# A change to a kernel

A Trainium2 kernel in raw Bass. Each change is traced through the code before it is run; then its result is given, and at the end why.

## The inputs

From the reference program:

~~~python
kernel_name = 'mk_flamingo_gated_d1_seqx_r2_0164e8'
~~~

The reference program's inputs, by name, type and shape:

~~~text
x: float32 [4, 2048, 512]
ctx_768: float32 [4, 77, 384]
g_xattn: float32 [1]
g_ffn: float32 [1]
L0_xattn_Wq: float32 [512, 1024]
L0_xattn_Wk: float32 [384, 1024]
L0_xattn_Wv: float32 [384, 1024]
L0_xattn_Wo: float32 [1024, 512]
L0_xattn_bo: float32 [512]
L0_ffn_W: float32 [8, 512, 512]
L0_ffn_b: float32 [8, 512]
L0_ffn_logits: float32 [8]
L0_ffn_u: float32 [8]
~~~

## The kernel

This version passes the check below. Parts that the changes do not touch are left out, as marked.

~~~python
from contextlib import ExitStack
import concourse.bass as bass
from concourse import mybir
ALU = mybir.AluOpType
ACT = mybir.ActivationFunctionType
AX = mybir.AxisListType
F32 = mybir.dt.float32
F16 = mybir.dt.float16
U32 = mybir.dt.uint32
P = 128
HEADS = 16
DH = 64
# ... lines 13 to 18 left out
def flamingo_layer(nc, x, ctx_in, g_xattn, g_ffn, wq, wk, wv, wo, bo, ffn_w, ffn_b, logits, u, out):
    B, SQ, D = x.shape
    _, J, CD = ctx_in.shape
    ID = HEADS * DH
    HJ = HEADS * J
    NOPS = ffn_w.shape[0]
    KT = D // P
    CT = CD // P
    HP = ID // P
    BJ = B * J
    JS = J - 1
    HS = HEADS * JS
    BS = B * JS
# ... lines 32 to 43 left out
    FOURS = HP // 2
    assert BODY == (MAIN + 1) * P and TAIL % 2 == 0 and TAIL + TH <= P
    HB = 512 // J
    BANKS = [(h, min(h + HB, HEADS)) for h in range(0, HEADS, HB)]
    NT = B * NQ
    RING = 2 * B
    FIRST = 6
    LOOPS = (NT - 2 - FIRST) // RING
    HD = D // 2
    PAIRS = NT // 2 - 1
    PRODUCTS = 7
    assert B == 4 and D == 512 and len(BANKS) == 3 and (NT - 2 - FIRST) % RING == 0
    with ExitStack() as stack:
# ... lines 57 to 60 left out
        class Carve:
            def __init__(self, base):
                self.base, self.at = base, 0
            def take(self, words):
                self.at += words
                return self.base[:, self.at - words:self.at]
        A_WORDS = B * HJ
        fold_area = sb("fold_area", [P, KT * A_WORDS])
        a_split = [fold_area[:, k * A_WORDS:k * A_WORDS + B * HS].bitcast(F16).rearrange("p (s b n) -> p s b n", s=2, b=B) for k in range(KT)]
        c = Carve(fold_area)
        wo_raw = c.take(HP * D).rearrange("p (h n) -> p h n", h=HP)
        assert c.at <= A_WORDS
        c.at = A_WORDS
        wv_raw = c.take(CT * ID).rearrange("p (k n) -> p k n", k=CT)
        ctx_raw = c.take(B * CD)[0:J, :].rearrange("p (b n) -> p b n", b=B)
        assert c.at <= 2 * A_WORDS
        c.at = 2 * A_WORDS
        wk_raw = c.take(CT * ID).rearrange("p (k n) -> p k n", k=CT)
        ctxT = c.take(CT * BJ).rearrange("p (k n) -> p k n", k=CT)
        ctxT_from_last = c.take(CT * BS).rearrange("p (k n) -> p k n", k=CT)
        assert c.at <= 3 * A_WORDS
        c.at = 3 * A_WORDS
        wq_raw = c.take(KT * ID).rearrange("p (k n) -> p k n", k=KT)
        assert c.at <= 4 * A_WORDS
        MAIN_WORDS = B * 2 * MAIN * D // 2
        vw_area = sb("vw_area", [P, MAIN_WORDS + KT * B * SIDE // 2])
        vw = vw_area[:, 0:MAIN_WORDS].bitcast(F16).rearrange("p (b s c n) -> p b s c n", b=B, s=2, c=MAIN)
        vw_side = vw_area[:, MAIN_WORDS:].bitcast(F16).rearrange("p (t b c n) -> p t b c n", t=KT, b=B, c=4)
        assert KT * B * SIDE // 2 <= MAIN_WORDS // B
        sides = vw_area[:, (B - 1) * MAIN_WORDS // B:MAIN_WORDS].bitcast(F16).rearrange("p (t b n) -> p t b n", t=KT, b=B)
        work = sb("work", [P, 16592])
# ... lines 92 to 98 stand in the diff
        bo_split = xT.bitcast(F16).rearrange("p (s n) -> p s n", s=2)
        xT = xT.bitcast(F16).rearrange("p (s k n) -> p s k n", s=2, k=KT)
        room_b = c.take(D)
        xs = c.take(D).bitcast(F16).rearrange("p (s n) -> p s n", s=2)
        folds = c.at
        probs = c.take(HJ)
        xn_late = at(folds - HD, D)
        ps = c.take(KEYS // 2).bitcast(F16)
        pT = c.take(KEYS // 2).bitcast(F16).rearrange("p (c n) -> p c n", n=P)
        wf_split = c.take(PRODUCTS * D).bitcast(F16).rearrange("p (m s k n) -> p m s k n", m=PRODUCTS, s=2, k=2)
        x2T_at = c.at
        x2T = c.take(PRODUCTS * HD).bitcast(F16)
        x2s = c.take(D).bitcast(F16)
        room_a = c.take(D)
        room_c = c.take(HD)
# ... lines 114 to 120 stand in the diff
        lone_stage = [c.take(D).bitcast(F16).rearrange("p (s n) -> p s n", s=2) for _ in range(2)]
        lone_turned = [c.take(D).bitcast(F16).rearrange("p (s j k n) -> p s j k n", s=2, j=2, k=2) for _ in range(2)]
        corner_raw = c.take(D).rearrange("p (k n) -> p k n", k=2)
        corner_split = c.take(D).bitcast(F16).rearrange("p (s k n) -> p s k n", s=2, k=2)
        last_group = c.take(HD).bitcast(F16).rearrange("p (s n) -> p s n", s=2)
        wf_raw = at(x2T_at, KT * D).rearrange("p (k n) -> p k n", k=KT)
        wf_quarter = [[wf_raw[:, 2 * r:2 * r + 2, n * HD:(n + 1) * HD] for n in range(2)] for r in range(2)]
        wf_sum = [room.rearrange("p (k n) -> p k n", k=2) for room in (xr[:, RING - 2, :], xr[:, RING - 1, :], room_b)]
        c = Carve(work)
        c.at = folds
# ... lines 131 to 139 stand in the diff
        pick_area = sb("pick_area", [P, 88])
        pick, pick_idx = pick_area[0:1, 0:80], pick_area[0:1, 80:88].bitcast(U32)
        cst = sb("cst", [P, 32])
# ... lines 143 to 181 left out
        wf_hi, wf_lo = sem("wf_hi"), sem("wf_lo")
        a_done, a_hi, a_lo = sem("a_done"), sem("a_hi"), sem("a_lo")
        v_folded, vw_hi, vw_lo = sem("v_folded"), sem("vw_hi"), sem("vw_lo")
        side_done, side_staged, side_hi, side_lo, side_turned = (
            sem("side_done"), sem("side_staged"), sem("side_hi"), sem("side_lo"), sem("side_turned"))
        v_staged, v_stage_hi, v_stage_lo = sem("v_staged"), sem("v_stage_hi"), sem("v_stage_lo")
        k_staged, k_stage_hi, k_stage_lo = sem("k_staged"), sem("k_stage_hi"), sem("k_stage_lo")
# ... lines 189 to 192 left out
        wf_again, wf_summed = sem("wf_again"), sem("wf_summed")
        x_loaded = [sem(f"x_loaded{r}") for r in range(RING)]
        turn_due = sem("turn_due")
        out_stored = [sem(f"out_stored{r}") for r in range(RING)]
        x_stats, x_var, ve1_ready, x_rstd, xn_ready = (
            sem("x_stats"), sem("x_var"), sem("ve1_ready"), sem("x_rstd"), sem("xn_ready"))
        x_hi, x_lo, xT_turned = sem("x_hi"), sem("x_lo"), sem("xT_turned")
        s_done, mx_ready, nmx_ready, exp_done = sem("s_done"), sem("mx_ready"), sem("nmx_ready"), sem("exp_done")
        last_zeroed = sem("last_zeroed")
        rsum_ready, p_ready, p_hi, p_lo, pT_turned, pad_zeroed = (
            sem("rsum_ready"), sem("p_ready"), sem("p_hi"), sem("p_lo"), sem("pT_turned"), sem("pad_zeroed"))
# ... lines 204 to 213 left out
        def tile(o, m, lag):
            return o + (m + lag) // RING, (m + lag) % RING
        def valid(o):
            return not isinstance(o, int) or 0 <= o < NT // RING
        def nth(o, m, per=1):
            return o * (RING * per) + m * per
        def nth_pair(o, m, per=1):
            return o * (RING // 2 * per) + m // 2 * per
        def number(o, m):
            return o * RING + m if isinstance(o, int) else None
        def is_tile(o, m, *n):
            return number(o, m) in n
        def positive(o, m, back):
            return not isinstance(o, int) or o * RING + m - back >= 0
        def paired(o, m):
            return not isinstance(o, int) or 0 <= o * RING + m < 2 * PAIRS
# ... lines 230 to 236 left out
        def group_stage(g, last=False):
            if last:
                return last_group
            return x2s[:, 0:2 * (HD if g == 3 else D)].rearrange("p (s n) -> p s n", s=2)
        def operand(i):
            g, j = ((0, 0), (0, 1), (2, 0), (1, 0), (3, 0), (1, 1), (2, 1))[i]
            return group_place(g)[:, :, j]
        def lone_bank(n, half):
            return banks[:, 2 * (n - 2 * PAIRS) + half, 0:HD]
        AS_LOADED, AS_SUMMED = (0, 1, 6), (4, 3, 2, 5)
        def xn_place(o, m):
            return room_b if is_tile(o, m, 0, 1) else xn_late
        def xT_place(o, m):
            return xT_second if is_tile(o, m, 1) else xT
# ... lines 251 to 257 stand in the diff
            return pT_last if is_tile(o, m, NT - 1) else pT
        def s_bank(m, k):
            h0, h1 = BANKS[k]
            return banks[:, (3 * m + k) % S_BANKS, HB * JS - (h1 - h0) * JS:HB * JS]
        def s_heads(m, k):
            h0, h1 = BANKS[k]
            cols = banks[:, (3 * m + k) % S_BANKS, HB * JS - (h1 - h0) * JS:HB * JS + h1 - h0]
            return cols.rearrange("p (j h) -> p h j", h=h1 - h0)
        def steps(eng, step):
            for n in range(FIRST):
                step(0, n)
            with eng.Fori(0, LOOPS) as o:
                for n in range(RING):
                    step(*tile(o, FIRST, n))
            for n in range(FIRST + LOOPS * RING, NT + 2):
                step(*tile(0, 0, n))
        UNITS = KT * HP
        VALUES = B * FOURS
        ROUND = [0, 4, 6, 2]
        STAGED_VALUES = [3, 6, 9, 12, 14]
        STAGED_KEYS = [3, 7, 11, 15, 19, 23, 30]
        V_GROUPS = [(0, 2), (2, 4), (4, 6), (6, 7), (7, 8)]
        PROJECT, REMAINDER, VALUE, SPREAD, TURN, KEY, PASS = range(7)
        VISITS = [(PROJECT, 0), (PROJECT, 1), (PROJECT, 2), (REMAINDER, 0), (VALUE, 0), (PROJECT, 3), (REMAINDER, 1), (VALUE, 1),
                  (SPREAD, 0), (TURN, 0), (REMAINDER, 2), (VALUE, 2), (REMAINDER, 3), (KEY, 0), (KEY, 1), (VALUE, 3), (TURN, 1),
                  (PASS, 0), (KEY, 2), (KEY, 3), (VALUE, 4), (PASS, 1), (KEY, 4), (KEY, 5), (VALUE, 5), (TURN, 2), (KEY, 6), (KEY, 7), (VALUE, 6),
                  (KEY, 8), (KEY, 9), (VALUE, 7), (TURN, 3), (KEY, 10), (KEY, 11), (VALUE, 8), (KEY, 12), (KEY, 13), (VALUE, 9),
                  (KEY, 14), (KEY, 15)]
        for n in range(10, VALUES):
            VISITS += [(VALUE, n)] + [(KEY, v) for v in (16 + (n - 10) * 8 // 6, 17 + (n - 10) * 8 // 6) if v < 16 + (n - 9) * 8 // 6]
        VISITS += [(KEY, v) for v in range(UNITS - HP, UNITS)]
        assert [n for kind, n in VISITS if kind == KEY] == list(range(UNITS))
        assert sorted(ROUND[VISITS.index((KEY, v)) % len(ROUND)] for v in (UNITS - HP, UNITS - HP + 1)) == [0, 2]
        def place_of(kind, n=0):
            return VISITS.index((kind, n))
        def pair_of(kind, n=0):
# ... lines 294 to 298 left out
        def key_unit(v):
            return (1 + v % 2, v // 2) if v < 2 * HP else ((v // HP + 1) % KT, v % HP)
        def staged(n):
            return n in STAGED_VALUES
        def staged_before(n):
            return sum(m < n for m in STAGED_VALUES)
        def key_staged(v):
            return v in STAGED_KEYS
        def key_staged_before(v):
            return sum(key_staged(n) for n in range(v))
        def highs_after(n):
            return n + 1 - staged_before(n + 1)
        def key_highs_after(v):
            return v + 1 - key_staged_before(v + 1)
        def pair_banks(first):
            return banks[:, first:first + 2, 0:BS].rearrange("p e (b j) -> p b j e", b=B)
# ... lines 315 to 318 left out
        def pair_of_heads(k, s, h):
            n = [h0 <= 2 * h < h1 for h0, h1 in BANKS].index(True)
            h0, h1 = BANKS[n]
# ... lines 322 to 325 left out
        def probs_of(h0, h1):
            first = (h0 * J - BANKS[2][0] * J) % HJ
# ... lines 328 to 334 left out
        def low(lo, value, scale, hi):
            return nc.vector.scalar_tensor_tensor(out=lo, in0=value, scalar=scale, in1=hi, op0=ALU.mult, op1=ALU.subtract)
        @block.sync
        def _(sp):
# ... lines 339 to 347 left out
            sp.dma_start(room_b, bo.rearrange("(a n) -> a n", a=1).to_broadcast([P, D])).then_inc(bo_loaded, 16)
            for n in range(4):
                rows = slice(n * HP // 4, (n + 1) * HP // 4)
# ... lines 351 to 355 left out
            op = sp.value_load(pick_idx[0:1, 0:1], min_val=0, max_val=NOPS - 1)
            sp.dma_start(wf_raw, ffn_w[bass.ds(op, 1), :, :].rearrange("o (k p) n -> p (o k) n", p=P)).then_inc(wf_loaded, 16)
# ... lines 358 to 364 stand in the diff
            def turn_x(o1, m1):
                due(x_lo, nth(o1, m1) + 1)
                if positive(o1, m1, 1) and not is_tile(o1, m1, 1):
                    due(s_done, nth(o1, m1, len(BANKS)))
                sp.dma_start_transpose(xT_place(o1, m1).rearrange("p s k n -> p (s k) n"),
                                       xs.rearrange("p s n -> p (s n)")).then_inc(xT_turned, 16)
            def load_x(ol, ml):
                if positive(ol, ml, RING):
                    sp.wait_ge(out_stored[ml], nth(ol, 0, 16) // RING if isinstance(ol, int) else ol * 16)
                if is_tile(ol, ml, RING - 1):
                    sp.wait_ge(xT_turned, 32)
                batch, rows = rows_of(ol, ml)
                sp.dma_start(xr[:, ml, :], x[batch, rows, :]).then_inc(x_loaded[ml], 16)
# ... lines 378 to 381 left out
            for t in range(KT):
                sp.wait_ge(side_lo, 4 * (t + 1))
# ... lines 384 to 386 left out
            sp.wait_ge(side_turned, 16 * KT)
            for b in range(B):
# ... lines 389 to 403 stand in the diff
                    ended = tile(o, m, -6)
                    if valid(ended[0]) and paired(*ended) and not is_tile(o, m, NT):
                        store_pair(*ended)
                    pair = tile(o, m, -4)
                    if valid(pair[0]) and paired(*pair):
# ... lines 409 to 412 left out
                    for lag in (2, 3):
                        ol, ml = tile(o, m, lag)
                        if valid(ol):
                            load_x(ol, ml)
                    if valid(o1) and not is_tile(o, m, 0):
                        turn_x(o1, m1)
                    if is_tile(o, m, NT):
                        turn_lone(NT - 2)
                    if valid(pair[0]) and paired(*pair):
                        due(x2_lo, nth_pair(*pair, GROUPS) + 4)
                        turn_group(3, is_tile(o, m, NT))
                else:
                    pair = tile(o, m, -3)
                    if valid(pair[0]) and paired(*pair):
# ... lines 427 to 430 left out
                    if valid(o1):
                        turn_x(o1, m1)
                    if valid(pair[0]) and paired(*pair):
# ... lines 434 to 437 left out
                if is_tile(o, m, NT - 1):
                    sp.wait_ge(s_done, len(BANKS) * NT)
                    sp.dma_start(corner_raw, ffn_w[bass.ds(op, 1), 0:HD, HD:D].rearrange("o (k p) n -> p (o k) n", p=P)).then_inc(corner_loaded, 16)
                if valid(o):
                    turned = probs_place(o, m)
# ... lines 443 to 449 stand in the diff
                    if early:
                        for s, half_ready in enumerate((p_hi, p_lo)):
# ... lines 452 to 455 left out
                    if early:
                        sp.dma_start_transpose(turned[:, EARLY:NC, :], ps[:, EARLY * P:LOW]).then_inc(pT_parts[2], 16)
                    due(p_lo, nth(o, m, 4) + 4)
                    start = NC + EARLY if early else 0
# ... lines 460 to 467 left out
            def store_pair(o, m):
                sp.wait_ge(f_added, nth_pair(o, m, PRODUCTS) + PRODUCTS)
                for half in range(2):
                    batch, rows = rows_of(o, m + half)
                    sp.dma_start(out[batch, rows, :], xr[:, m + half, :]).then_inc(out_stored[m + half], 16)
# ... lines 473 to 478 left out
            def store_lone(n):
                o, m = tile(0, 0, n)
                batch, rows = rows_of(o, m)
                if n == NT - 1:
                    for half in range(2):
                        cols = slice(half * HD, (half + 1) * HD)
                        sp.wait_ge(out_ready, 2 * (n - 2 * PAIRS) + half + 1)
                        sp.dma_start(out[batch, rows, cols], xr[:, m, cols]).then_inc(out_stored[m], 16)
                else:
                    sp.wait_ge(out_ready, 2 * (n - 2 * PAIRS) + 2)
                    sp.dma_start(out[batch, rows, :], xr[:, m, :]).then_inc(out_stored[m], 16)
            steps(sp, step)
            for r in range(RING):
                sp.wait_ge(out_stored[r], 16 * (NT // RING) + (16 if r == (NT - 1) % RING else 0))
        @block.gpsimd
        def _(pool):
# ... lines 495 to 511 left out
            for b in range(B):
                keys = ctxT[:, :, b * J:(b + 1) * J]
                pool.wait_ge(ctxT_copied, b + 1)
                nc.gpsimd.tensor_tensor(ctxT_from_last[:, :, b * JS:(b + 1) * JS], keys[:, :, 0:JS], keys[:, :, JS:J].to_broadcast([P, CT, JS]),
                                        ALU.subtract).then_inc(ctxT_shifted, 1)
            nc.gpsimd.memset(sides.rearrange("p t b (s n) -> p (t b s) n", s=2)[:, :, 2 * P - (P - TAIL - TH):2 * P], 0.0).then_inc(pads_set, 1)
            def side_split(t):
# ... lines 519 to 522 left out
                nc.gpsimd.tensor_tensor(side[:, :, 2 * P:3 * P], value[:, :, 0:P], side[:, :, 0:P], ALU.subtract).then_inc(side_lo, 1)
                for n, at in enumerate((P + TAIL, 3 * P + TAIL)):
                    half = slice(P + n * TH, P + (n + 1) * TH)
                    nc.gpsimd.tensor_tensor(side[:, :, at:at + TH], value[:, :, half], side[:, :, half], ALU.subtract).then_inc(side_lo, 1)
                nc.gpsimd.tensor_copy(side[:, :, 3 * P:3 * P + TAIL], side[:, :, P:P + TAIL]).then_inc(side_lo, 1)
            def value_split(n):
# ... lines 529 to 533 left out
                nc.gpsimd.tensor_tensor(value_chunks(n, 1), value, value_chunks(n, 0), ALU.subtract).then_inc(v_stage_lo, 1)
            def key_split(v):
                k, h = key_unit(v)
                n = key_staged_before(v)
# ... lines 538 to 541 left out
                nc.gpsimd.tensor_tensor(pair_of_heads(k, 1, h), value, pair_of_heads(k, 0, h), ALU.subtract).then_inc(k_stage_lo, 1)
            for kind, n in VISITS:
                if kind == REMAINDER:
                    side_split(n)
                if kind == VALUE and staged(n):
                    value_split(n)
                if kind == KEY and key_staged(n):
# ... lines 549 to 574 stand in the diff
                if valid(o2):
                    pool.wait_ge(x2_var, nth(o2, m2) + 1)
                    nc.gpsimd.tensor_tensor(ve2, mv2[:, 1:2], eps, ALU.add).then_inc(ve2_ready, 1)
                    pool.wait_ge(ve2_ready, nth(o2, m2) + 1)
                    nc.gpsimd.tensor_tensor(rstd2, ve2, neg_half, ALU.pow).then_inc(x2_rstd, 1)
                if valid(o2):
                    pool.wait_ge(x2n_ready, nth(o2, m2) + 1)
                if valid(o2) and m % 2 == 1 and paired(o2, m2):
                    pair = nth_pair(o2, m2, GROUPS)
                    left, right = slice(0, HD), slice(HD, D)
# ... lines 585 to 588 left out
                    nc.gpsimd.tensor_tensor(room_b[:, left], room_a[:, left], room_b[:, left], ALU.subtract).then_inc(x2_summed, 1)
                    pool.wait_ge(x2_summed, pair + 2)
                    pool.wait_ge(x2_lo, pair + 1)
                    nc.gpsimd.tensor_tensor(room_a[:, left], room_c, room_a[:, left], ALU.subtract).then_inc(x2_summed, 1)
                    pool.wait_ge(x2_summed, pair + 3)
                    nc.gpsimd.tensor_tensor(room_a[:, right], room_a[:, right], room_a[:, left], ALU.subtract).then_inc(x2_summed, 1)
                if valid(o2):
                    if is_tile(o2, m2, 0):
                        pool.wait_ge(bias_ready, 1)
                    if is_tile(o2, m2, NT - 2, NT - 1):
                        pool.wait_ge(x2_lone_lo, number(o2, m2) - 2 * PAIRS + 1)
# ... lines 600 to 607 stand in the diff
            for b in range(B):
                act.wait_ge(ctxT_done, b + 1)
                nc.scalar.copy(ctxT[:, :, b * J:(b + 1) * J],
# ... lines 611 to 621 left out
            def x_normalized(o1, m1):
                act.wait_ge(x_rstd, nth(o1, m1, 2) + 2)
                if not is_tile(o1, m1, 0, 1):
                    act.wait_ge(xT_turned, nth(o1, m1, 16))
                    act.wait_ge(p_lo, nth(o1, m1, 4) - 4)
                nc.scalar.activation(xn_place(o1, m1), xr[:, m1, :], ACT.Identity, bias=nm1, scale=rstd1).then_inc(xn_ready, 1)
            def x_high(o1, m1):
                act.wait_ge(xn_ready, nth(o1, m1) + 1)
                if positive(o1, m1, 1):
                    act.wait_ge(xT_turned, nth(o1, m1, 16))
                nc.scalar.activation(xs[:, 0, :], xn_place(o1, m1), ACT.Copy, scale=2.0 ** XN_BITS).then_inc(x_hi, 1)
            for h0, h1 in V_GROUPS:
                act.wait_ge(v_done, h1)
                nc.scalar.copy(vT[:, h0:h1, :], banks[:, h0:h1, 0:BJ]).then_inc(v_copied, 1)
            def copy_k(n):
                act.wait_ge(k_done, 2 * n + 2)
                nc.scalar.copy(kT[:, 2 * n:2 * n + 2, :],
                               banks[:, pair_of(PROJECT, n):pair_of(PROJECT, n) + 2, 0:BS]).then_inc(k_copied, 1)
# ... lines 640 to 642 left out
            nc.scalar.activation(vT[:, 5:HP, :], vT[:, 5:HP, :], ACT.Copy, scale=scale_v).then_inc(v_scaled_end, 1)
            def side_copied(t):
# ... lines 645 to 647 left out
                if t >= 2:
                    act.wait_ge(side_lo, 4 * (t - 1))
                for e in range(2):
                    place = side_stage[t % 2].rearrange("p b (i e m) -> p b i e m", i=FOURS, e=2)[:, :, :, e, :]
                    value = banks[:, pair_of(REMAINDER, t) + e, 0:B * HP * REST].rearrange("p (b i m) -> p b i m", b=B, i=FOURS)
                    nc.scalar.copy(place, value).then_inc(side_staged, 1)
            def value_high(n):
                first = pair_of(VALUE, n)
                act.wait_ge(v_folded, 4 * (n + 1))
                if n >= VALUES - FOURS:
                    act.wait_ge(side_turned, 16 * KT)
                if staged(n):
                    m = staged_before(n)
                    if m == 1:
                        act.wait_ge(side_lo, 4 * KT)
                    if m >= 2:
                        act.wait_ge(v_stage_lo, m - 1)
# ... lines 665 to 667 left out
            def key_high(v):
                k, h = key_unit(v)
                first = pair_of(KEY, v)
                act.wait_ge(a_done, 2 * (v + 1))
                if key_staged(v):
                    n = key_staged_before(v)
                    if n >= 2:
                        act.wait_ge(k_stage_lo, n - 1)
                    nc.scalar.copy(k_stage[n % 2], banks[:, first:first + 2, 0:BS]).then_inc(k_staged, 1)
# ... lines 677 to 683 left out
            for kind, n in VISITS:
# ... lines 685 to 690 left out
                if kind == KEY:
                    key_high(n)
                if kind == TURN and n % 2 == 1:
                    copy_q(n)
                if (kind, n) == (VALUE, 2):
# ... lines 696 to 701 stand in the diff
                act.wait_ge(nmx_ready, nth(o, m, len(BANKS)) + k + 1)
                o1, m1 = tile(o, m, 1)
                if k == 2 and valid(o1):
                    act.wait_ge(x_lo, nth(o1, m1) + 1)
# ... lines 706 to 709 left out
            def probs_high(o, m, n):
                h0, h1 = heads_of(PIECES[n])
                act.wait_ge(p_ready, nth(o, m, 2) + n + 1)
                if not positive(o, m, 1):
# ... lines 714 to 722 stand in the diff
                nc.scalar.activation(by_rest(ps[:, MAIN * P + h0 * REST:MAIN * P + h1 * REST]), values[:, :, CORE:J], ACT.Copy,
                                     scale=2.0 ** PROB_BITS).then_inc(p_hi, 1)
            def group_high(g, value, last=False):
                nc.scalar.activation(group_stage(g, last)[:, 0, :], value, ACT.Copy, scale=2.0 ** XN_BITS).then_inc(x2_hi, 1)
            def group_high_of(o, m, g):
# ... lines 728 to 735 left out
                elif g == 1:
# ... lines 737 to 739 left out
                elif g == 2:
# ... lines 741 to 751 left out
            def weights_high(places):
                (b11, b12), (b21, b22) = wf_quarter
                t1, t2, t4 = wf_sum
                act.wait_ge(scale_f_ready, 1)
                act.wait_ge(wf_again, 16)
                for i in places:
                    if i == 4:
                        act.wait_ge(wf_summed, 4)
                    part = (b11, b21, t2, b12, t1, t4, b22)[i]
                    nc.scalar.activation(wf_split[:, i, 0], part, ACT.Copy, scale=scale_f).then_inc(wf_hi, 1)
            def step(o, m):
                o1, m1 = tile(o, m, 1)
                pair = tile(o, m, -4 if m % 2 == 0 else -3)
# ... lines 765 to 777 stand in the diff
                if is_tile(o, m, 2):
                    act.wait_ge(bias_loaded, 16)
                    act.wait_ge(gate_ready, 1)
# ... lines 781 to 787 left out
                if valid(o):
                    exponentials(o, m, 2)
                    probs_high(o, m, 0)
                    probs_high(o, m, 1)
# ... lines 792 to 800 stand in the diff
        def _(dve):
            draw_logits, shifted_logits = pick[0:1, 0:8], pick[0:1, 16:24]
            dve.wait_ge(small_loaded, 32)
            nc.vector.reduce_max(pick[0:1, 34:35], draw_logits, AX.X).then_inc(pick_step, 1)
            dve.wait_ge(pick_step, 1)
            nc.vector.tensor_scalar(shifted_logits, draw_logits, pick[0:1, 34:35], None, ALU.subtract).then_inc(pick_step, 1)
            dve.wait_ge(pick_step, 6)
            nc.vector.tensor_scalar(pick[0:1, 56:64], shifted_logits, pick[0:1, 33:34], None, ALU.subtract).then_inc(pick_step, 1)
            dve.wait_ge(pick_step, 7)
            nc.vector.tensor_tensor(pick[0:1, 64:72], pick[0:1, 56:64], pick[0:1, 48:56], ALU.subtract).then_inc(pick_step, 1)
# ... lines 811 to 819 left out
            def power_of_two(m, bank, at=0):
                dve.wait_ge(amax_spread[m], 1)
                nc.vector.reduce_max(top[:, m:m + 1], banks[:, bank, at:at + P], AX.X).then_inc(pow_step[m], 1)
# ... lines 823 to 827 left out
            def x_moments(o1, m1):
                dve.wait_ge(x_loaded[m1], o1 * 16 + 16)
                nc.vector.bn_stats(bn1, xr[:, m1, :]).then_inc(x_stats, 1)
            def x_variance():
                nc.vector.bn_aggr(mv1, bn1).then_inc(x_var, 1)
            def x_low(o1, m1):
                dve.wait_ge(x_hi, nth(o1, m1) + 1)
                low(xs[:, 1, :], xn_place(o1, m1), 2.0 ** XN_BITS, xs[:, 0, :]).then_inc(x_lo, 1)
            def value_part(n):
                dve.wait_ge(v_copied, n + 1)
                part(VV, n, vT[:, V_GROUPS[n][0]:V_GROUPS[n][1], :])
# ... lines 839 to 842 left out
            for n in range(4):
                dve.wait_ge(wo_loaded[n], 16)
                part(WO, n, wo_raw[:, n * HP // 4:(n + 1) * HP // 4, :])
# ... lines 846 to 871 left out
            for h0, h1 in ((0, 1), (1, 2), (2, 5)):
                nc.vector.tensor_scalar(vT[:, h0:h1, :], vT[:, h0:h1, :], scale_v, None, ALU.mult).then_inc(v_scaled, 1)
            def value_low(n):
# ... lines 875 to 878 left out
                nc.vector.tensor_tensor(value_chunks(n, 1), banks[:, first:first + 2, :], value_chunks(n, 0), ALU.subtract).then_inc(vw_lo, 1)
            def key_low(v):
# ... lines 881 to 884 left out
                if v in (UNITS - HP, UNITS - HP + 1):
                    first = pair_of(KEY, v)
                    nc.vector.memset(banks[:, first:first + 2, HB * JS:HB * J], 0.0).then_inc(last_zeroed, 1)
                nc.vector.tensor_tensor(pair_of_heads(k, 1, h), pair_banks(pair_of(KEY, v)), pair_of_heads(k, 0, h),
                                        ALU.subtract).then_inc(a_lo, 1)
# ... lines 890 to 917 left out
            nc.vector.tensor_tensor(bo_split[0:1, 1, :], room_b[0:1, :], bo_split[0:1, 0, :], ALU.subtract).then_inc(bo_ready, 1)
            for kind, n in VISITS:
                if kind == VALUE:
                    value_low(n)
                if kind == KEY:
# ... lines 923 to 927 left out
                if (kind, n) == (PROJECT, 2):
                    for half in range(2):
                        dve.wait_ge(wq_loaded[half], 16)
                        part(WQ, half, wq_raw[:, half * KT // 2:(half + 1) * KT // 2, :])
# ... lines 932 to 943 left out
                if (kind, n) == (PROJECT, 3):
                    x_moments(0, 0)
                    dve.wait_ge(x_stats, 1)
                    x_variance()
                if (kind, n) == (KEY, 1):
# ... lines 949 to 959 stand in the diff
                dve.wait_ge(s_done, nth(o, m, NB) + k + 1)
                nc.vector.reduce_max(mx[:, h0:h1], s_heads(m, k), AX.X).then_inc(mx_ready, 1)
# ... lines 962 to 970 left out
            def probs_low(o, m, n):
# ... lines 972 to 976 left out
                low(by_core(lo[:, cols]), values[:, :, 0:CORE], 2.0 ** PROB_BITS, by_core(hi[:, cols])).then_inc(p_lo, 1)
                cols = slice(MAIN * P + h0 * REST, MAIN * P + h1 * REST)
                low(by_rest(lo[:, cols]), values[:, :, CORE:J], 2.0 ** PROB_BITS, by_rest(hi[:, cols])).then_inc(p_lo, 1)
            def attention_sum(o, m):
# ... lines 981 to 983 left out
                nc.vector.scalar_tensor_tensor(out=xr[:, m, :], in0=o_ps, scalar=o_scale, in1=xr[:, m, :],
                                               op0=ALU.mult, op1=ALU.add).then_inc(x2_ready, 1)
                dve.wait_ge(x2_ready, nth(o, m) + 1)
                nc.vector.bn_stats(bn2, xr[:, m, :]).then_inc(x2_stats, 1)
            def x2_variance(o, m):
                nc.vector.bn_aggr(mv2, bn2).then_inc(x2_var, 1)
            def x2_normalized(o, m):
# ... lines 991 to 993 left out
                elif positive(o, m, 2):
                    dve.wait_ge(x2_lo, nth_pair(o, m, GROUPS) - (1 if m % 2 == 0 else 2))
                nc.vector.tensor_scalar(room_b if m % 2 else room_a, xr[:, m, :], mv2[:, 0:1], rstd2, ALU.subtract, ALU.mult).then_inc(x2n_ready, 1)
# ... lines 997 to 1006 left out
            def corner_low():
                dve.wait_ge(corner_hi, 1)
                nc.vector.scalar_tensor_tensor(out=corner_split[:, 1], in0=corner_raw, scalar=scale_f, in1=corner_split[:, 0],
                                               op0=ALU.mult, op1=ALU.subtract).then_inc(corner_lo, 1)
            def added(o, m, i):
# ... lines 1012 to 1015 left out
                cols = (slice(0, HD), slice(0, HD), slice(0, HD), slice(HD, D), slice(HD, D), slice(0, HD), slice(HD, D))[i]
                half = xr[:, m + tile_half, cols]
# ... lines 1018 to 1027 left out
            def lone_output(n, half):
                o, m = tile(0, 0, n)
                cols = slice(half * HD, (half + 1) * HD)
                dve.wait_ge(f_lone, 2 * (n - 2 * PAIRS) + half + 1)
# ... lines 1032 to 1037 stand in the diff
                for n, i in enumerate(places):
                    part = (b11, b21, t2, b12, t1, t4, b22)[i]
                    dve.wait_ge(wf_hi, highs + n + 1)
                    nc.vector.scalar_tensor_tensor(out=wf_split[:, i, 1], in0=part, scalar=scale_f, in1=wf_split[:, i, 0],
                                                   op0=ALU.mult, op1=ALU.subtract).then_inc(wf_lo, 1)
# ... lines 1043 to 1067 left out
            def step(o, m):
# ... lines 1069 to 1073 left out
                o1, m1 = tile(o, m, 1)
                on, mn = tile(o, m, 2)
# ... lines 1076 to 1080 left out
                grouped = valid(pair[0]) and paired(*pair)
                multiplied = valid(begun[0]) and paired(*begun)
                if even and valid(ended[0]) and paired(*ended):
                    added(*ended, 6)
                if not even and multiplied:
                    added(*begun, 2)
# ... lines 1087 to 1112 stand in the diff
                if valid(o):
# ... lines 1114 to 1132 stand in the diff
            def split_products(ps, lhs, rhs, first, last, onto=False):
                for n, (l, r) in enumerate(((0, 0), (0, 1), (1, 0))):
                    mm = nc.tensor.matmul(ps, lhs(l), rhs(r), start=first and n == 0, stop=last and n == 2, skip_group_check=onto)
                return mm
            def spread(m, bank, at=0):
                pe.wait_ge(amax_ready[m], 1)
                nc.tensor.transpose(banks[:, bank, at:at + P], amax[:, m:m + 1].to_broadcast([P, P]), ident).then_inc(amax_spread[m], 1)
            def keep_running(count, bank=HP - 1):
# ... lines 1141 to 1151 left out
            for k in range(CT):
                pe.wait_ge(wv_loaded[k], 16)
                for h in range(HP):
                    mm = nc.tensor.matmul(banks[:, h, 0:BJ], wv_raw[:, k, h * P:(h + 1) * P], ctxT[:, k, :],
# ... lines 1156 to 1158 left out
            def keys_of(h):
                if h == 0:
                    pe.wait_ge(ctxT_shifted, B)
                if h % (HP // 2) == 0:
                    pe.wait_ge(wk_loaded[h // (HP // 2)], 16)
                for k in range(CT):
                    mm = nc.tensor.matmul(banks[:, pair_of(PROJECT, h // 2) + h % 2, 0:BS], wk_raw[:, k, h * P:(h + 1) * P], ctxT_from_last[:, k, :],
                                          start=k == 0, stop=k == CT - 1)
                mm.then_inc(k_done, 1)
            def query_turned(n):
# ... lines 1169 to 1171 left out
                for h in (2 * n, 2 * n + 1):
                    for k in range(KT):
# ... lines 1174 to 1176 left out
            def taken_before(place):
# ... lines 1178 to 1188 left out
                elif kind == REMAINDER:
                    pe.wait_ge(side_staged, 2 * (n + 1))
                elif kind == VALUE and staged(n):
                    pe.wait_ge(v_staged, staged_before(n) + 1)
                elif kind == VALUE:
                    pe.wait_ge(vw_lo, highs_after(n))
                elif kind == SPREAD:
                    for m in (KK, WQ, WF):
                        pe.wait_ge(pow_step[m], 1)
                elif kind == TURN:
                    pe.wait_ge(wqT_copied[n % 2], n // 2 + 1)
                elif key_staged(n):
                    pe.wait_ge(k_staged, key_staged_before(n) + 1)
                else:
                    pe.wait_ge(a_lo, key_highs_after(n))
            def remainder(t):
                first = pair_of(REMAINDER, t)
                for h in range(HP):
                    for e in range(2):
# ... lines 1208 to 1211 left out
                        if h == HP - 1:
                            mm.then_inc(side_done, 1)
            def value_unit(n):
                b, four = n // FOURS, n % FOURS
                first = pair_of(VALUE, n)
                for a in range(2):
                    for e in range(2):
                        rows, h = slice(DH * e, DH * e + DH), 2 * four + a
                        nc.tensor.matmul(banks[CORE * a:CORE * (a + 1), first + e, :], vT[rows, h, b * J:b * J + CORE], wo_raw[rows, h, :],
                                         start=True, stop=True).then_inc(v_folded, 1)
            def key_fold(v):
                k, h = key_unit(v)
                for e in range(2):
                    rows = slice(DH * e, DH * e + DH)
                    nc.tensor.matmul(banks[:, pair_of(KEY, v) + e, 0:BS], wqT[rows, h, k * P:(k + 1) * P], kT[rows, h, :],
                                     start=True, stop=True).then_inc(a_done, 1)
            for place, (kind, n) in enumerate(VISITS):
# ... lines 1229 to 1252 left out
                if kind == KEY and n < 2 * HP and n % 4 == 0:
                    pe.wait_ge(wqT_copied[n // 4 % 2], n // 8 + 1)
                if kind == KEY:
                    key_fold(n)
            def bank_folded(n):
                taken = max(v for v in range(UNITS) if pair_of(KEY, v) == n // 2 * 2)
                pe.wait_ge(a_lo, key_highs_after(max(taken, UNITS - HP - 1)))
                pe.wait_ge(k_stage_lo, key_staged_before(UNITS - HP))
                pe.wait_ge(k_staged, key_staged_before(taken + 1))
            def heads_folded(n):
                needed = UNITS - HP + (2, 5, 7)[n]
                pe.wait_ge(a_lo, key_highs_after(needed))
                pe.wait_ge(k_stage_lo, key_staged_before(needed + 1))
            def all_folded():
                pe.wait_ge(a_lo, key_highs_after(UNITS - 1))
                pe.wait_ge(k_stage_lo, key_staged_before(UNITS))
            def scores(o, m):
                pe.wait_ge(xT_turned, nth(o, m, 16) + 16)
                turned = xT_place(o, m)
                for n, (h0, h1) in enumerate(BANKS):
# ... lines 1273 to 1276 left out
                    elif is_tile(o, m, 1) and n == 0:
                        all_folded()
                    elif n == 0:
                        pe.wait_ge(exp_done, nth(o, m, HEADS) - HEADS)
                    else:
                        pe.wait_ge(exp_done, nth(o, m, HEADS) - HEADS + BANKS[n - 1][1])
                    for k in LAST_FOLDED:
                        if is_tile(o, m, 0) and k == LAST_FOLDED[-1]:
                            heads_folded(n)
                        mm = split_products(s_bank(m, n), lambda s: turned[:, s, k, :],
                                            lambda s: a_split[k][:, s, m % B, h0 * JS:h1 * JS], k == LAST_FOLDED[0], k == LAST_FOLDED[-1])
# ... lines 1288 to 1294 stand in the diff
                    pe.wait_ge(pT_turned, nth(o, m, 16) + 16)
                if positive(o, m, 1):
                    pe.wait_ge(x2_ready, nth(o, m))
                else:
                    all_folded()
                    pe.wait_ge(vw_lo, highs_after(VALUES - 1))
                    pe.wait_ge(v_stage_lo, len(STAGED_VALUES))
                    pe.wait_ge(side_turned, 16 * KT)
# ... lines 1303 to 1305 left out
                if early:
# ... lines 1307 to 1309 left out
                    pe.wait_ge(pT_parts[1], turns)
                    for ch in range(EARLY):
                        nc.tensor.matmul(o_ps, turned[:, NC + ch, :], values_of(0, ch), start=False, stop=False)
                    pe.wait_ge(pT_parts[2], turns)
# ... lines 1314 to 1421 left out
~~~

## The check

Each version is built for the chip and then run in the instruction-level simulator with its race detector on. The run must end, and the outputs must be finite and agree with the reference within bounds. A version can fail by a data race, a semaphore race, a deadlock, NaN or inf, wrong values, a read of memory that it has not written, or a refusal by the build. The simulator fills memory that was never written with NaN and refuses most reads of bytes that still belong to an earlier tile.

## Change 1, to the kernel above

~~~diff
--- before.py
+++ after.py
@@ -92,7 +92,7 @@
         def at(start, words):
             return work[:, start:start + words]
         xr = at(0, RING * D).rearrange("p (r n) -> p r n", r=RING)
-        vT = at(D, HP * BJ).rearrange("p (h n) -> p h n", h=HP)
+        vT = at(2 * D, HP * BJ).rearrange("p (h n) -> p h n", h=HP)
         c = Carve(work)
         c.at = RING * D
         xT = c.take(D)
@@ -114,7 +114,6 @@
         bias = c.take(D)
         assert c.at == 16592
         ident = bias[:, 0:P]
-        xT_second = xr[:, RING - 1, :].bitcast(F16).rearrange("p (s k n) -> p s k n", s=2, k=KT)
         pT_last = fold_area[:, 0:KEYS // 2].bitcast(F16).rearrange("p (c n) -> p c n", n=P)
         c = Carve(fold_area)
         c.at = A_WORDS
@@ -131,9 +130,10 @@
         kT = c.take(HP * BS).rearrange("p (h n) -> p h n", h=HP)
         wqT = c.take(HP * D).rearrange("p (h n) -> p h n", h=HP)
         k_stage = [c.take(2 * BS).rearrange("p (e n) -> p e n", e=2),
-                   at(D + HP * BJ, 2 * BS).rearrange("p (e n) -> p e n", e=2)]
-        assert c.at <= x2T_at and D + HP * BJ + 2 * BS <= RING * D
+                   at(2 * D + HP * BJ, 2 * BS).rearrange("p (e n) -> p e n", e=2)]
+        assert c.at <= x2T_at and 2 * D + HP * BJ + 2 * BS <= RING * D
         free = x2T_at + KT * D
+        xT_second = at(free, D).bitcast(F16).rearrange("p (s k n) -> p s k n", s=2, k=KT)
         v_stage = [at(start, 2 * D).rearrange("p (e n) -> p e n", e=2) for start in (x2T_at, free)]
         side_stage = [at(start, B * HEADS * REST).rearrange("p (b n) -> p b n", b=B) for start in (x2T_at + 2 * D, free)]
         assert free + 2 * D <= 16592 - D and 2 * D + B * HEADS * REST <= KT * D
@@ -251,7 +251,7 @@
         PIECES = [(0, 2), (2, 3)]
         EARLY = BANKS[1][1] * CORE // P
         def turned_early(o, m):
-            return is_tile(o, m, 0, NT - 1)
+            return is_tile(o, m, 0, 1, NT - 1)
         def heads_of(piece):
             return BANKS[piece[0]][0], BANKS[piece[1] - 1][1]
         def probs_place(o, m):
@@ -358,7 +358,8 @@
             for n in range(2):
                 rows = slice(n * KT // 2, (n + 1) * KT // 2)
                 sp.dma_start(wq_raw[:, rows, :], wq.rearrange("(k p) n -> p k n", p=P)[:, rows, :]).then_inc(wq_loaded[n], 16)
-            sp.dma_start(xr[:, 0, :], x[0, 0:P, :]).then_inc(x_loaded[0], 16)
+            for n in range(2):
+                sp.dma_start(xr[:, n, :], x[n, 0:P, :]).then_inc(x_loaded[n], 16)
             def due(semaphore, count):
                 sp.wait_ge(semaphore, count)
                 sp.sem_inc(turn_due, 1)
@@ -389,15 +390,14 @@
                 for s in range(2):
                     sp.dma_start(vw_side[TAIL + TH:TAIL + TH + 1, :, b, 2 * s + 1, :],
                                  bo_split[0:1, s, :].rearrange("p (t n) -> p t n", t=KT)).then_inc(bo_set, 16)
-            sp.wait_ge(v_folded, 4 * VALUES)
-            sp.dma_start(xr[:, 1, :], x[1, 0:P, :]).then_inc(x_loaded[1], 16)
             sp.wait_ge(bo_set, 16 * 2 * B)
             turn_x(0, 0)
+            sp.wait_ge(side_lo, 4 * KT)
+            sp.wait_ge(v_stage_lo, len(STAGED_VALUES) // 2 * 2)
+            turn_x(0, 1)
             sp.wait_ge(v_stage_lo, len(STAGED_VALUES))
-            sp.wait_ge(side_lo, 4 * KT)
             sp.dma_start(wf_raw, ffn_w[bass.ds(op, 1), :, :].rearrange("o (k p) n -> p (o k) n", p=P)).then_inc(wf_again, 16)
-            sp.wait_ge(k_stage_lo, key_staged_before(UNITS))
-            turn_x(0, 1)
+            sp.wait_ge(v_folded, 4 * VALUES)
             def step(o, m):
                 o1, m1 = tile(o, m, 1)
                 if m % 2 == 0:
@@ -443,7 +443,7 @@
                     early = turned_early(o, m)
                     if not positive(o, m, 1):
                         sp.wait_ge(pad_zeroed, 2)
-                    elif not early:
+                    elif not is_tile(o, m, NT - 1):
                         due(o_done, nth(o, m))
                     if is_tile(o, m, 1):
                         sp.dma_start(bias, ffn_b[bass.ds(op, 1), :].to_broadcast([P, D])).then_inc(bias_loaded, 16)
@@ -549,26 +549,13 @@
                     key_split(n)
                 if (kind, n) == (REMAINDER, 1):
                     x_scale(0, 0)
-                if (kind, n) == (KEY, 24):
+                if (kind, n) == (KEY, 7):
                     x_scale(0, 1)
             pool.wait_ge(a_done, 2 * UNITS)
             both = ps.rearrange("p (s n) -> p s n", s=2)
             nc.gpsimd.memset(both[:, :, BODY + TAIL + TH:LOW], 0.0).then_inc(pad_zeroed, 1)
             pool.wait_ge(pad_zeroed, 1)
             nc.gpsimd.memset(both[:, :, BODY + TAIL + TH:BODY + TAIL + TH + 1], 2.0 ** PROB_BITS).then_inc(pad_zeroed, 1)
-            def weights_summed():
-                (b11, b12), (b21, b22) = wf_quarter
-                t1, t2, t4 = wf_sum
-                pool.wait_ge(wf_again, 16)
-                pool.wait_ge(p_lo, 4)
-                nc.gpsimd.tensor_tensor(t1, b12, b11, ALU.subtract).then_inc(wf_summed, 1)
-                pool.wait_ge(wf_summed, 1)
-                nc.gpsimd.tensor_tensor(b12, b22, b12, ALU.subtract).then_inc(wf_summed, 1)
-                pool.wait_ge(s_done, 2 * len(BANKS))
-                nc.gpsimd.tensor_tensor(t2, b22, t1, ALU.subtract).then_inc(wf_summed, 1)
-                pool.wait_ge(wf_summed, 3)
-                pool.wait_ge(x_lo, 2)
-                nc.gpsimd.tensor_tensor(t4, b21, t2, ALU.subtract).then_inc(wf_summed, 1)
             def step(o, m):
                 on, mn = tile(o, m, 2)
                 o2, m2 = tile(o, m, -2)
@@ -600,8 +587,6 @@
                     nc.gpsimd.tensor_tensor(xr[:, m2, :], xr[:, m2, :], bias, ALU.add).then_inc(x2b_ready, 1)
                 if valid(on):
                     x_scale(on, mn)
-                if is_tile(o, m, 0):
-                    weights_summed()
             steps(pool, step)
         @block.scalar
         def _(act):
@@ -696,6 +681,10 @@
                     x_normalized(0, 0)
                 if (kind, n) == (REMAINDER, 3):
                     x_high(0, 0)
+                if (kind, n) == (KEY, 15):
+                    x_normalized(0, 1)
+                if (kind, n) == (KEY, 17):
+                    x_high(0, 1)
             act.wait_ge(exp_scale_ready, 2)
             def exponentials(o, m, k):
                 h0, h1 = BANKS[k]
@@ -714,9 +703,9 @@
                     act.wait_ge(pad_zeroed, 2)
                 elif n == 0:
                     act.wait_ge(pT_turned, nth(o, m, 16))
-                    if is_tile(o, m, 1):
+                    if is_tile(o, m, 1, 2):
                         for part_turned in pT_parts:
-                            act.wait_ge(part_turned, 16)
+                            act.wait_ge(part_turned, 16 * m)
                 values = by_head(probs_of(h0, h1))
                 nc.scalar.activation(by_core(ps[:, h0 * CORE:h1 * CORE]), values[:, :, 0:CORE], ACT.Copy,
                                      scale=2.0 ** PROB_BITS).then_inc(p_hi, 1)
@@ -765,13 +754,13 @@
                 grouped = valid(pair[0]) and paired(*pair)
                 if is_tile(o, m, NT + 1):
                     lone_high(NT - 1)
-                if valid(o1):
+                if valid(o1) and not is_tile(o, m, 0):
                     x_normalized(o1, m1)
                     x_high(o1, m1)
                 if grouped:
                     group_high_of(*pair, 2 if m % 2 == 0 else 0)
                 if is_tile(o, m, 0):
-                    weights_high(AS_LOADED[:2])
+                    weights_high(AS_LOADED)
                 if valid(o):
                     exponentials(o, m, 0)
                     exponentials(o, m, 1)
@@ -792,9 +781,7 @@
                     act.wait_ge(p_hi, nth(o, m, 4) + 4)
                     nc.scalar.copy(ps.rearrange("p (s n) -> p s n", s=2)[:, :, HJ:HJ + TH],
                                    ps[:, BODY:HJ].rearrange("p (s n) -> p s n", s=2)).then_inc(p_tail, 1)
-                if is_tile(o, m, 0):
-                    weights_high(AS_LOADED[2:])
-                if is_tile(o, m, 1):
+                if is_tile(o, m, 2):
                     weights_high(AS_SUMMED)
             steps(act, step)
         @block.vector
@@ -949,11 +936,12 @@
                     x_low(0, 0)
                 if (kind, n) == (KEY, 12):
                     scales()
-                if (kind, n) == (KEY, 24):
+                if (kind, n) == (KEY, 4):
                     x_moments(0, 1)
-                if (kind, n) == (KEY, 25):
                     dve.wait_ge(x_stats, 2)
                     x_variance()
+                if (kind, n) == (KEY, 18):
+                    x_low(0, 1)
             NB = len(BANKS)
             def maxima(o, m, k):
                 h0, h1 = BANKS[k]
@@ -1032,6 +1020,19 @@
                 dve.wait_ge(x2b_ready, n + 1)
                 nc.vector.scalar_tensor_tensor(out=xr[:, m, cols], in0=lone_bank(n, half), scalar=f_scale, in1=xr[:, m, cols],
                                                op0=ALU.mult, op1=ALU.add).then_inc(out_ready, 1)
+            def weights_crossed():
+                (b11, b12), (b21, b22) = wf_quarter
+                dve.wait_ge(wf_again, 16)
+                dve.wait_ge(k_stage_lo, key_staged_before(UNITS))
+                nc.vector.tensor_tensor(wf_sum[0], b12, b11, ALU.subtract).then_inc(wf_summed, 1)
+                dve.wait_ge(wf_summed, 1)
+                nc.vector.tensor_tensor(b12, b22, b12, ALU.subtract).then_inc(wf_summed, 1)
+            def weights_summed():
+                (b11, b12), (b21, b22) = wf_quarter
+                t1, t2, t4 = wf_sum
+                nc.vector.tensor_tensor(t2, b22, t1, ALU.subtract).then_inc(wf_summed, 1)
+                dve.wait_ge(wf_summed, 3)
+                nc.vector.tensor_tensor(t4, b21, t2, ALU.subtract).then_inc(wf_summed, 1)
             def weights_low(places, highs):
                 (b11, b12), (b21, b22) = wf_quarter
                 t1, t2, t4 = wf_sum
@@ -1087,26 +1088,32 @@
                     added(*begun, 3)
                 if valid(o2):
                     dve.wait_ge(x2_stats, nth(o2, m2) + 1)
-                if is_tile(o, m, 0):
-                    x_low(o1, m1)
                 if valid(o):
                     maxima(o, m, 0)
+                if is_tile(o, m, 0):
+                    weights_crossed()
                 if grouped:
                     group_low_of(*pair, 2 if even else 0)
                 if valid(o2):
                     x2_variance(o2, m2)
                 if valid(o):
                     maxima(o, m, 1)
+                if is_tile(o, m, 0):
+                    x_moments(on, mn)
+                if is_tile(o, m, 1):
+                    x_low(o1, m1)
                 if valid(o2):
                     x2_normalized(o2, m2)
                 if valid(o):
                     maxima(o, m, 2)
-                if valid(o1) and not is_tile(o, m, 0):
+                if is_tile(o, m, 0):
+                    dve.wait_ge(x_stats, nth(on, mn) + 1)
+                    x_variance()
+                    weights_summed()
+                if valid(o1) and not is_tile(o, m, 0, 1):
                     x_low(o1, m1)
                 if is_tile(o, m, 1):
                     weights_low(AS_LOADED, 0)
-                if is_tile(o, m, 2):
-                    weights_low(AS_SUMMED, len(AS_LOADED))
                 if multiplied:
                     added(*begun, 0 if even else 4)
                     added(*begun, 1 if even else 5)
@@ -1114,19 +1121,22 @@
                     softmax(o, m, 0)
                 if grouped:
                     group_low_of(*pair, 3 if even else 1)
-                if valid(on):
+                ahead = valid(on) and not is_tile(o, m, 0)
+                if ahead:
                     x_moments(on, mn)
-                if valid(on):
+                if ahead:
                     dve.wait_ge(x_stats, nth(on, mn) + 1)
                 if valid(o):
                     softmax(o, m, 1)
-                if valid(on):
+                if ahead:
                     x_variance()
                 if valid(o):
                     probs_low(o, m, 0)
                     probs_low(o, m, 1)
                 if valid(op):
                     attention_sum(op, mp)
+                if is_tile(o, m, 2):
+                    weights_low(AS_SUMMED, len(AS_LOADED))
             steps(dve, step)
         @block.tensor
         def _(pe):
@@ -1288,7 +1298,7 @@
                     mm.then_inc(s_done, 1)
             def attention(o, m):
                 b, turned, early = m % B, probs_place(o, m), turned_early(o, m)
-                turns = 16 if is_tile(o, m, 0) else 32
+                turns = 16 * (m + 1 if is_tile(o, m, 0, 1) else 3)
                 if early:
                     pe.wait_ge(pT_parts[0], turns)
                 else:
~~~

### Trace

1. The hunks in order.
- `vT` moves from word D to 2D of `work`.
- `xT_second` leaves `xr[:, RING-1]`.
- `k_stage[1]` moves with `vT`. `xT_second` goes to `free`.
- `turned_early` gains tile 1.
- SP loads `xr[:, 1]` with `xr[:, 0]`.
- SP runs `turn_x(0, 1)` before `wf_again`. The `k_stage_lo` wait goes and the `v_folded` wait moves last.
- The `elif` before the `o_done` wait now excepts only tile NT-1.
- Pool: `x_scale(0, 1)` moves to KEY 7, and `weights_summed` is removed.
- ACT: tile 1's `x_normalized`/`x_high` move to KEY 15/17, with new `pT_parts` waits.
- ACT: `weights_high(AS_LOADED)` is whole before the exponentials of tile 0, and AS_SUMMED moves to the end of step 2.
- DVE: tile 1 moments at KEY 4, `x_low` at KEY 18, new `weights_crossed`/`weights_summed`, reordered step 0 to 2.
- PE: `turns` becomes 16, 32, 48.

2. Sizes. The `work` takes sum to 12800 + HJ + KEYS = 16592, so HJ + KEYS = 3792. KEYS = 2560 and HJ = 1232 fit, giving J = 77, JS = 76, BS = 304, CORE = 64 and HB = 6, with BANKS (0,6), (6,12), (12,16). In words: xr 0..4096, xT 4096..4608, room_b 4608..5120, xs 5120..5632, folds 5632. Then probs to 6864, ps to 8144, pT to 9424, wf_split 9424..13008, x2T_at 13008, x2s 14800..15312, room_a 15312..15824, bias 16080..16592.

3. Does the assert hold? 2D + HP*BJ + 2*BS = 1024 + 2464 + 608 = 4096, equal to RING*D. It holds exactly, and `xr[:, 1]` (512..1024) is clear of `vT`.

4. Is `xT_second` at 15056..15568 free when written? It shares `v_stage[1]` and `side_stage[1]`. SP waits `side_lo` 16 and `v_stage_lo` 4; staged values 1 and 3 use the odd slot and are done at 4. Later, `room_a` is written by `x2_normalized` of tile 0 in DVE step 2, after `maxima(2, 0)`, whose `s_done` comes after the scores of tile 1 on PE, and matmuls complete in order. Closed.

5. Can SP and ACT wait on each other? `x_high(0, 1)` at KEY 17 needs `xT_turned` 16. `turn_x(0, 0)` needs `x_lo` 1 (DVE KEY 1) and `bo_set`, behind `side_turned`; REMAINDER 3 is visited before KEY 0. `x_rstd` 4 needs Pool at KEY 7 and DVE at KEY 4. No cycle appears.

6. `room_b` for tile 1: `x_low(0, 0)` at DVE KEY 1 precedes the `bn_aggr` behind `x_var` 2, which Pool's `x_rstd` 4 follows. `weights_summed` writes t4 into `room_b` on DVE after `x_low(0, 1)`, which waited `x_hi` 2. Both orders stand.

7. Does the SP loss of `k_stage_lo` matter for xr? `weights_crossed` waits `k_stage_lo` 7 itself before writing `xr[:, 6]`, and `s_done` 1 precedes it, so the value matmuls reading `vT` are over. `load_x` of slots 6 and 7 comes in SP step 4, after the `p_lo` of tile 3, which DVE issues after `weights_low(AS_SUMMED)` of step 2. Closed.

8. Tile 1 turned early: `due(o_done, 1)` still guards `pT`. `probs_high` waits `pT_parts` 16 for tile 1 and 32 for tile 2. PE waits 16, 32, 48, matching one increment of 16 per early tile. No consumer of `turn_due` is printed.

9. Where does `weights_high(AS_LOADED)` write? AS_LOADED is (0, 1, 6). The old code ran `AS_LOADED[:2]` here and place 6 after the exponentials and `probs_high` of tile 0. `wf_split[:, 6, 0]` is 256 words at 9424 + 6*512 = 12496, thus 12496..12752.
The fold-phase carve starts at 5632: `kT` 2432 words to 8064, `wqT` 4096 to 12160, `k_stage[0]` 608 to 12768. So place 6's high half lies wholly inside `k_stage[0]`, whereas places 0 and 1 (9424..10448) lie in `wqT`.

10. Who reads `k_stage[0]` last? STAGED_KEYS end in 30 with `key_staged_before(30)` = 6, so `k_stage[6 % 2]` is slot 0. Pool's `key_split(30)` subtracts from it and then increments `k_stage_lo` to 7.

11. Does anything hold ACT until that read ends? ACT at KEY 30 waits `k_stage_lo` only to 5. At KEY 31, not staged, it waits `a_done` 64, a PE count; that closes `wqT` for places 0 and 1 but not Pool's read. Then come `exp_scale_ready` and, in step 0, `scale_f_ready` and `wf_again` 16. `wf_again` follows `v_stage_lo` 5, that is Pool's VALUE 14, visited before KEY 30; SP no longer waits `k_stage_lo`, and its former wait came after this DMA anyway. The printed head of `step` shows no other wait in step 0, since `x_normalized` is skipped for it.

12. Might the scores close it? `heads_folded(2)` on PE waits `k_stage_lo` 7, which reaches ACT through `s_done`, the maxima and `nmx_ready` in `exponentials`. That chain ordered place 6 in the old position. In the new order the exponentials come after `weights_high(AS_LOADED)`. DVE's `k_stage_lo` wait is likewise behind `maxima(0, 0)` and signals ACT too late. Lines 677 to 683 of `key_high` are left out; what is printed gives no order. Engines run independently and synchronize only through semaphores, as the Trainium skill's architecture page states, so Pool's read of `k_stage[0]` and ACT's write of `wf_split[:, 6, 0]` are unordered.

13. Remaining places: `weights_low(AS_LOADED)` in DVE step 1 follows `s_done` of tile 1, behind all folds. x2s overwrites b22's tail only in ACT step 3, after `x2n_ready` from later DVE steps. x2T turns in SP step 3 follow `x2_lo` from DVE step 3. These hold.

14. Weighed: layout, waits and counts close except place 6. The forecast is a data race between Pool's last `k_stage[0]` read and ACT's first write of `wf_split[:, 6]`. The doubt left is an unseen wait in `key_high`.

Verdict before the run: it fails with a data race (chance of passing: 17 in 100).

### Result

The version failed with a data race.

~~~text
RaceCondition: Single-core race (core 0)
WRITE(work) without proper synchronization with prior op READ(work) which is Pool instruction #68, but this WRITE is only synchronized with Pool instructions through #64.
Prior Instruction I-844 :  PL TensorTensor wait:S[k_stage_hi]>=7 out=[dt.float16@fold_area_set+5776:[[39424, 128], [1216, 4], [4, 76], [1, 2]]] in=[dt.float32@work_set+12160:[[16592, 128], [1, 304], [304, 2]], dt.float16@fold_area_set+912:[[39424, 128], [1216, 4], [4, 76], [1, 2]]] op=AluOpType.subtract  update:S[k_stage_lo]++1
Current Instruction I-1382 : ACT Activation out=[dt.float16@work_set+24992:[[33184, 128], [1, 512]]] in=[dt.float32@work_set+14288:[[16592, 128], [512, 2], [1, 256]], 0, dt.float32@red_set+46:[[64, 128], [1, 1]], 0] func=ActivationFunctionType.Copy  update:S[wf_hi]++1
~~~

## Trying a fix

Step 12 found this fault. The message's write at 24992 in float16 is word 12496, `wf_split[:, 6, 0]`; its read at word 12160 is `k_stage[0]`, in `key_split(30)`. ACT needs `k_stage_lo` at 7 before place 6; a wait there keeps the earlier `weights_high(AS_LOADED)`.

~~~diff
--- before.py
+++ after.py
@@ -761,4 +761,5 @@
                     group_high_of(*pair, 2 if m % 2 == 0 else 0)
                 if is_tile(o, m, 0):
+                    act.wait_ge(k_stage_lo, key_staged_before(UNITS))
                     weights_high(AS_LOADED)
                 if valid(o):
~~~

Pool raises `k_stage_lo` to 7 only when its last read of `k_stage[0]` is over, so the write of place 6 is ordered. ACT has already issued its part of KEY 30, and Pool's fold loop waits on nothing from ACT's step 0, so no cycle appears. The other places of `wf_split` are ordered by `a_done` or by the scores. What remains is a second fault hidden by the first, likeliest in left-out lines around `turn_due` or tile 1's early turn. Chance of passing: 77 in 100.

The patched version passed the check.

The run confirms that this wait closes the race and that nothing behind it fails the check; the patched version was not run on a chip. The patch cures the fault. It also holds places 0 and 1, which lie over `wqT` and not over `k_stage[0]`, so for them it orders more than this race needs. A wait inside `weights_high` under `i == 6` would spare them; that form was not run.

## Why change 1 failed

The deciding rule, from the Trainium skill's architecture page, is that engines synchronize only through semaphores. Before the change, place 6 came after the exponentials of tile 0, so the `k_stage_lo` wait of `heads_folded(2)` on PE reached ACT through `s_done` and `nmx_ready`.

A chip has the same hazard: ACT may overwrite words that Pool has yet to read. Whether timing would show it is not run.

The trace in hindsight. The forecast was right. Steps 9 to 12 decided it, and they hold: the word arithmetic that places `wf_split[:, 6, 0]` inside `k_stage[0]`, then the list of ACT's waits.

The doubt in step 14 about an unseen wait in `key_high` is settled: the message finds ACT synchronized with Pool only through #64, while the read is #68.

Step 8 left `turn_due` open, and step 13 leans partly on left-out lines. The failing run did not test those. The patched version passed with both parts unchanged, so no second fault showed behind the first.

To carry over. When a write moves earlier into a region that overlays a staging buffer, compute the overlap per piece and find which wait on the new path covers the buffer's last reader; here pieces 0 and 1 lay over `wqT`, guarded by `a_done`, and piece 6 over `k_stage[0]`, guarded by the exponentials it was moved ahead of.
